# A change to a kernel

A Trainium2 kernel in raw Bass. Each change is traced through the code before it is run; then its result is given, and at the end why.

## The inputs

From the reference program:

~~~python
kernel_name = 'mk_gnn_preln_d1_gnn_r32_7c4d70'
_drawn_inputs = setup_inputs
def setup_inputs(seed: int=0):
    np.random.seed(seed)
    _w = jnp.asarray
    def _rec_inputs():
        import jax
        import jax.numpy as jnp
        _gk = jax.random.key(seed)
        x = -0.000202 + 1 * jax.random.normal(jax.random.fold_in(_gk, 1), (3125, 128), jnp.float32)
        _s = jax.random.randint(jax.random.fold_in(_gk, 2), (50000,), 0, 3125, jnp.int32)
        _d = jax.random.randint(jax.random.fold_in(_gk, 3), (50000,), 0, 3125, jnp.int32)
        _loop = jnp.arange(3125, dtype=jnp.int32)
        src = jnp.concatenate([_s, _d, _loop])
        dst = jnp.concatenate([_d, _s, _loop])
        _o = jnp.argsort(dst, stable=True)
        src = src[_o]
        dst = dst[_o]
        edge_attr_3 = -3.57403e-05 + 0.999761 * jax.random.normal(jax.random.fold_in(_gk, 12), (103125, 3), jnp.float32)
        return (x, src, dst, edge_attr_3)
    x, src, dst, edge_attr_3 = _rec_inputs()
    def _L0_gnn_setup():
        import jax, jax.numpy as jnp
        import numpy as np
        N_NODES = 50000
        N_EDGES = 50000
        IN_FEAT = 128
        INTER_DIM = 128
        OUT_FEAT = 128
        EDGE_DIM = 3
        LEAKY_SLOPE = 0.01
        key = jax.random.key(seed)
        k = jax.random.split(key, 7)
        h = jax.random.normal(k[0], (N_NODES, IN_FEAT), dtype=jnp.float32)
        edge_w = jax.random.normal(k[1], (N_EDGES, EDGE_DIM), dtype=jnp.float32)
        W1 = jax.random.normal(k[2], (INTER_DIM, IN_FEAT + EDGE_DIM), dtype=jnp.float32) * 0.1
        W2 = jax.random.normal(k[3], (OUT_FEAT, IN_FEAT + INTER_DIM), dtype=jnp.float32) * 0.1
        b2 = jax.random.normal(k[4], (OUT_FEAT,), dtype=jnp.float32) * 0.01
        src = jax.random.randint(k[5], (N_EDGES,), 0, N_NODES, dtype=jnp.int64) if jax.config.jax_enable_x64 else jax.random.randint(k[5], (N_EDGES,), 0, N_NODES, dtype=jnp.int32)
        dst = jax.random.randint(k[6], (N_EDGES,), 0, N_NODES, dtype=src.dtype)
        return {'h': h, 'edge_w': edge_w, 'W1': W1, 'W2': W2, 'b2': b2, 'src': src, 'dst': dst}
    _L0_gnn_all = _L0_gnn_setup()
    _L0_gnn_in = {k: v for k, v in _L0_gnn_all.items() if k in ('W1', 'W2', 'b2')}
    del _L0_gnn_all
    return {'x': x, 'src': src, 'dst': dst, 'edge_attr_3': edge_attr_3, 'L0_gnn_W1': _L0_gnn_in['W1'], 'L0_gnn_W2': _L0_gnn_in['W2'], 'L0_gnn_b2': _L0_gnn_in['b2']}
def setup_inputs(seed=0):
    import zlib
    import numpy as np
    out = dict(_drawn_inputs(seed))
    spreads = {}
    factors = {'edge_attr_3': 4.252, 'L0_gnn_b2': 8.0}
    for name, (base, spread) in spreads.items():
        noise = np.random.default_rng([zlib.crc32(name.encode()), seed]).standard_normal(out[name].shape)
        drawn = base * np.exp(spread * noise) if base else spread * noise
        out[name] = jnp.asarray(drawn.astype(out[name].dtype))
    for name, factor in factors.items():
        out[name] = (out[name] * factor).astype(out[name].dtype)
    return out
~~~

## The kernel

This version passes the check below. Lines that stand in the diff are not repeated here, as marked.

~~~python
import numpy as np
P = 128
NODES, EDGES, EDIM = 3125, 103125, 3
F = 128
SLOPE, EPS = 0.01, 1e-5
TPG = 8
GROUP = TPG * P
GROUPS = -(-EDGES // GROUP)
DMA_TILES = TPG - 1
LAST_STAGED = GROUPS + 1
KE = TPG * EDIM
TILES = -(-NODES // P)
FULL = NODES // P
REST = NODES - FULL * P
TPC = 5
CHUNKS = TILES // TPC
NPAD = TILES * P
WIN = 64
SHIFT = 6
assert NPAD >= NODES + 1 + WIN - 1
BANK = 512
SLOT_CREDIT = 2
def build(nc, x, src_cols, src_last, dst_cols, dst_rows, edge_rows, w1a, w1b, w2a, w2b, b2, proj, src_narrow, out):
    import concourse.bass as bass
    from concourse import mybir
    from contextlib import ExitStack
    fp32, bf16, i32, i16 = mybir.dt.float32, mybir.dt.bfloat16, mybir.dt.int32, mybir.dt.int16
    ALU, ACT, AX = mybir.AluOpType, mybir.ActivationFunctionType, mybir.AxisListType
    ds = bass.ds
    with ExitStack() as ctx:
        def sb(name, shape, dt=fp32):
            return ctx.enter_context(nc.sbuf_tensor(name, shape, dt))
        def sem(name):
            return ctx.enter_context(nc.semaphore(name))
        x_sb = sb("x_sb", [P, TILES, F])
        norm = sb("norm", [P, TILES, F])
        h_t = sb("h_t", [F, NPAD])
        p_sb = sb("p_sb", [P, TILES, F])
        u_sb = sb("u_sb", [P, TILES, F])
        stats = sb("stats", [P, TILES, 6])
        mv = sb("mv", [P, TILES, 2])
        std = sb("std", [P, TILES])
# ... lines 43 to 53 stand in the diff
        dst_f = sb("dst_f", [P, GROUPS * TPG])
        dst_g = sb("dst_g", [GROUPS, GROUP], i32)
        span = sb("span", [GROUPS, 2], i32)
        trips = sb("trips", [GROUPS, 2], i32)
        meta = sb("meta", [1, GROUPS, 2], i32)
        columns = sb("columns", [P, NPAD])
        idx = sb("idx", [P, 2, TPG], i32)
        ring = sb("ring", [P, 2, TPG, F])
        edge_t = sb("edge_t", [KE, 2, P])
        t_sb = sb("t_sb", [P, 2, TPG, F])
        t_rest = sb("t_rest", [P, 2, TPG, F])
        t_low = sb("t_low", [P, 2, TPG, F], bf16)
        hot = sb("hot", [P, 2, TPG, WIN], bf16)
        hot_x = sb("hot_x", [P, TPG, WIN], bf16)
        ones_b = sb("ones_b", [P, P], bf16)
        sums = sb("sums", [F, 2, NPAD])
        last_i = sb("last_i", [GROUPS, P], i32)
        last_n = sb("last_n", [GROUPS, P], i16)
        src_all = sb("src_all", [P, 2, P], i16)
        node_of = sb("node_of", [P, TILES, P], i16)
        hot_t = sb("hot_t", [P, 2, TILES, P], bf16)
# ... lines 75 to 82 stand in the diff
        flat = ps[:, :, :].rearrange("p b c -> p (b c)")
        edge_ps = flat[:, 0:DMA_TILES * F]
        last_ps = [ps[:, 2, 0:F], ps[:, 3, 0:F]]
        sum_ps = [flat[:, 4 * BANK:4 * BANK + 2 * WIN], flat[:, 5 * BANK:5 * BANK + 2 * WIN]]
        sum_x = flat[:, 4 * BANK + 2 * P:4 * BANK + 2 * P + 2 * WIN]
        low_ps = flat[:, 6 * BANK:8 * BANK]
# ... lines 89 to 103 stand in the diff
        parts0, rest1, parts1, parts2 = sem("parts0"), sem("rest1"), sem("parts1"), sem("parts2")
        staged = sem("staged")
        pool_tick = sem("pool_tick")
        gathered = [sem("gathered0"), sem("gathered1")]
        edge_in = [sem("edge_in0"), sem("edge_in1")]
        src_all_in = [sem("src_all_in0"), sem("src_all_in1")]
        edge_done, filled, picked, last_filled, hott_ready = (
            sem("edge_done"), sem("filled"), sem("picked"), sem("last_filled"), sem("hott_ready"))
        low_done, t_ready, rest_ready, parts_ready, hot_ready = (
            sem("low_done"), sem("t_ready"), sem("rest_ready"), sem("parts_ready"), sem("hot_ready"))
# ... lines 114 to 120 stand in the diff
        x_rows = x[0:FULL * P, :].rearrange("(t p) f -> p t f", p=P)
        @block.sync
        def _(sp):
            for c in range(CHUNKS):
                t1 = min((c + 1) * TPC, FULL)
# ... lines 126 to 140 stand in the diff
            def load_sources(g, s):
# ... lines 142 to 147 stand in the diff
                sp.wait_ge(hott_ready, g - 1)
                load_sources(g, s)
            with sp.Fori(1, (GROUPS - 1) // 2) as i:
                for s in range(2):
                    load_group(i * 2 + s, s)
            load_group(GROUPS - 1, 0)
            for c in range(CHUNKS):
                sp.wait_ge(fin_done, c + 1)
                t1 = min((c + 1) * TPC, FULL)
                sp.dma_start(out_rows[:, c * TPC:t1, :], res[:, c * TPC:t1, :]).then_inc(out_done, 16)
            sp.dma_start(out[FULL * P:NODES, :], res[0:REST, FULL, :]).then_inc(out_done, 16)
            sp.wait_ge(out_done, 16 * (CHUNKS + 1))
# ... lines 160 to 175 stand in the diff
            pool.wait_ge(proj_out, 16 * CHUNKS)
            def gather(g, s):
                pool.wait_ge(staged, g + 1)
                pool.sem_inc(pool_tick, 1)
                pool.wait_ge(filled, g + 1)
                pool.sem_inc(pool_tick, 1)
                for t in range(DMA_TILES):
                    nc.gpsimd.indirect_dma_start(
                        ring[:, s, t, :], None, proj,
                        bass.IndirectOffsetOnAxis(ap=idx[:, s, t:t + 1], axis=0),
                        compute_op=ALU.add).then_inc(gathered[s], 16)
            gather(0, 0)
            gather(1, 1)
            with pool.Fori(1, (GROUPS - 1) // 2) as i:
                for s in range(2):
                    gather(i * 2 + s, s)
# ... lines 192 to 220 stand in the diff
                               edge_ps).then_inc(filled, 1)
            def fill_last(g, s):
                act.wait_ge(picked, g + 1)
                nc.scalar.copy(ring[:, s, DMA_TILES, :], last_ps[s]).then_inc(last_filled, 1)
            def low(g, s, uses):
                act.wait_ge(last_filled, g + 1)
                act.wait_ge(gathered[s], uses * 16 * DMA_TILES)
                if not (isinstance(g, int) and g == 0):
                    act.wait_ge(t_ready, g)
                nc.scalar.mul(low_ps, ring[:, s].rearrange("p t f -> p (t f)"), SLOPE).then_inc(low_done, 1)
            def refill(g, s):
                act.wait_ge(t_ready, g - 1)
                fill(g, s)
# ... lines 234 to 252 stand in the diff
                low(i * 2 + 2, 0, i + 2)
# ... lines 254 to 259 stand in the diff
                tiles = slice(c * TPC, (c + 1) * TPC)
                dve.wait_ge(std_done, c + 1)
                nc.vector.reciprocal(rstd[:, tiles], std[:, tiles]).then_inc(rstd_done, 1)
                dve.wait_ge(rstd_done, c + 1)
                for t in range(c * TPC, (c + 1) * TPC):
                    nc.vector.tensor_scalar(norm[:, t, :], x_sb[:, t, :], mv[:, t, 0:1], rstd[:, t:t + 1],
                                            ALU.subtract, ALU.mult).then_inc(norm_done, 1)
            for c in range(CHUNKS):
                dve.wait_ge(x_in[c], 32 if c == CHUNKS - 1 else 16)
                for t in range(c * TPC, (c + 1) * TPC):
                    nc.vector.bn_stats(stats[:, t, :], x_sb[:, t, :]).then_inc(stats_done, 1)
                dve.wait_ge(stats_done, (c + 1) * TPC)
                for t in range(c * TPC, (c + 1) * TPC):
                    last = nc.vector.bn_aggr(mv[:, t, :], stats[:, t, :])
# ... lines 274 to 280 stand in the diff
            dve.wait_ge(span_done, 2)
            nc.vector.tensor_tensor(span[:, 0:1], span[:, 1:2], trips[:, 0:1], ALU.subtract).then_inc(dif_done, 1)
            dve.wait_ge(dif_done, 1)
# ... lines 284 to 294 stand in the diff
                    columns[:, ds(at, WIN)].unsqueeze(1).to_broadcast([P, TPG, WIN]), ALU.is_equal)
# ... lines 296 to 328 stand in the diff
                msgs, low = ring[:, s].rearrange("p t f -> p (t f)"), low_ps
                whole, rest, least = (a[:, s].rearrange("p t f -> p (t f)") for a in (t_sb, t_rest, t_low))
                dve.wait_ge(sums_ready, g + SLOT_CREDIT - 1)
                dve.wait_ge(low_done, g + 1)
                nc.vector.tensor_tensor(whole, msgs, low, ALU.max).then_inc(t_ready, 1)
                if restage:
                    stage(g + 2, s)
                dve.wait_ge(t_ready, g + 1)
                nc.vector.tensor_tensor(rest, whole, upper(whole), ALU.subtract).then_inc(rest_ready, 1)
                dve.wait_ge(rest_ready, g + 1)
                nc.vector.tensor_tensor(least, rest, upper(rest), ALU.subtract).then_inc(parts_ready, 1)
                if not first:
                    dve.wait_ge(sums_ready, g + SLOT_CREDIT)
                    dve.wait_ge(summed, g + SLOT_CREDIT - 1)
                    accumulate(sum_ps[1 - s], dve.snap(prev_reg, min_val=0, max_val=NODES)).then_inc(summed, 1)
                with dve.If(more > 0):
                    dve.reg_mov(at_reg, base)
                    with dve.Fori(0, more):
                        dve.reg_add(at_reg, at_reg, WIN)
                        at = dve.snap(at_reg, min_val=0, max_val=NODES)
                        dve.reg_add(extra_reg, extra_reg, 1)
                        extras = dve.snap(extra_reg)
                        one_hot(hot_x[:, :, :], g, at).then_inc(xhot_ready, 1)
                        dve.wait_ge(summed, g + SLOT_CREDIT)
                        dve.wait_ge(xsums_ready, extras)
                        accumulate(sum_x, at).then_inc(xsummed, 1)
                        dve.wait_ge(xsummed, extras)
                dve.reg_mov(prev_reg, base)
                if not last:
                    following = dve.value_load(meta[0:1, ds(g + 1, 1), 0], min_val=0, max_val=NODES)
                    if first:
                        one_hot(hot[:, 1 - s], g + 1, following).then_inc(hot_ready, 1)
                    else:
                        dve.wait_ge(sums_ready, g + SLOT_CREDIT)
                        one_hot(hot[:, 1 - s], g + 1, following).then_inc(hot_ready, 1)
                    dve.reg_mov(base_reg, following)
                if sources:
                    dve.wait_ge(picked, g + 2)
                    one_hot_sources(g + 3, 1 - s, uses)
            group(0, 0, 2, first=True)
            with dve.Fori(0, (GROUPS - 5) // 2) as i:
                group(i * 2 + 1, 1, i + 3)
                group(i * 2 + 2, 0, i + 3)
            group(GROUPS - 4, 1, (GROUPS + 1) // 2)
            group(GROUPS - 3, 0, 0, sources=False)
            group(GROUPS - 2, 1, 0, restage=False, sources=False)
            group(GROUPS - 1, 0, 0, restage=False, sources=False, last=True)
            dve.wait_ge(sums_ready, GROUPS + SLOT_CREDIT)
            dve.wait_ge(summed, GROUPS - 1 + SLOT_CREDIT)
            accumulate(sum_ps[(GROUPS - 1) % 2], dve.snap(base_reg, min_val=0, max_val=NODES)).then_inc(summed, 1)
            dve.wait_ge(degree_ps, 1)
# ... lines 380 to 401 stand in the diff
                    t = c * TPC + j
# ... lines 403 to 417 stand in the diff
                for lo, hi in ((0, BANK), (BANK, DMA_TILES * F)):
                    last = nc.tensor.matmul(edge_ps[:, lo:hi], edge_t[:, s, :], diag[:, lo:hi], start=True, stop=True)
                last.then_inc(edge_done, 1)
            def pick(s):
                for c in range(TILES):
                    for part in range(3):
# ... lines 424 to 448 stand in the diff
                for t in range(TPG):
                    parts = (upper(t_sb[:, s, t, :]), upper(t_rest[:, s, t, :]), t_low[:, s, t, :])
                    for n, part in enumerate(parts):
                        nc.tensor.matmul(dst[:, 0:WIN], part, one_hots[:, t, :],
                                         start=(t == 0 and n == 0), stop=(t == TPG - 1 and n == 2))
                for t in range(TPG):
                    last = nc.tensor.matmul(dst[:, WIN:2 * WIN], ones_b[:, :], one_hots[:, t, :],
                                            start=(t == 0), stop=(t == TPG - 1))
                return last
            extra_reg = pe.alloc_register("pe_extra_reg")
            pe.reg_mov(extra_reg, 0)
            def group(g, s):
                more = pe.value_load(meta[0:1, ds(g, 1), 1], min_val=0, max_val=NODES >> SHIFT)
                pe.wait_ge(summed, g + SLOT_CREDIT - 1)
                pe.wait_ge(hot_ready, g + 1)
                pe.wait_ge(parts_ready, g + 1)
                products(sum_ps[s], s, hot[:, s]).then_inc(sums_ready, 1)
                with pe.If(more > 0):
                    with pe.Fori(0, more):
                        pe.reg_add(extra_reg, extra_reg, 1)
                        extras = pe.snap(extra_reg)
                        pe.wait_ge(xhot_ready, extras)
                        products(sum_x, s, hot_x[:, :, :]).then_inc(xsums_ready, 1)
            def next_rows(g, s, uses):
                pe.wait_ge(filled, g)
                pe.wait_ge(last_filled, g - 1)
                pe.wait_ge(edge_in[s], uses * 16)
# ... lines 476 to 492 stand in the diff
                    pe.wait_ge(fin_done, c - 2)
                for j in range(TPC):
                    t = c * TPC + j
                    last = nc.tensor.matmul(wide[c % 3][:, j * P:(j + 1) * P], sums[:, 0, t * P:(t + 1) * P], w2b_sb[:, :],
                                            start=True, stop=True)
                last.then_inc(fin_ps, 1)
def kernel(x, src, dst, edge_attr_3, L0_gnn_W1, L0_gnn_W2, L0_gnn_b2):
    import concourse.bacc as bacc
    from concourse import mybir
    from concourse.bass_utils import run_bass_kernel_spmd
    x, src, dst, edge = (np.asarray(a) for a in (x, src, dst, edge_attr_3))
    w1, w2, b2 = (np.asarray(a) for a in (L0_gnn_W1, L0_gnn_W2, L0_gnn_b2))
    src_pad = np.zeros((LAST_STAGED + 1) * GROUP, src.dtype)
    src_pad[:EDGES] = src
    dst_pad = np.full(GROUPS * GROUP, NODES, dst.dtype)
    dst_pad[:EDGES] = dst
    edge_pad = np.zeros((GROUPS * GROUP, EDIM), edge.dtype)
    edge_pad[:EDGES] = edge
    arrays = {
        "x": x,
        "src_cols": np.ascontiguousarray(src_pad.reshape(-1, P).T),
        "src_last": np.ascontiguousarray(src_pad[:GROUPS * GROUP].reshape(GROUPS, TPG, P)[:, TPG - 1]),
        "dst_cols": np.ascontiguousarray(dst_pad.reshape(-1, P).T),
        "dst_rows": dst_pad.reshape(GROUPS, GROUP),
        "edge_rows": np.ascontiguousarray(edge_pad.reshape(GROUPS, TPG, P, EDIM).transpose(0, 1, 3, 2).reshape(GROUPS, KE, P)),
        "w1a": np.ascontiguousarray(w1[:, :F].T),
        "w1b": np.ascontiguousarray(w1[:, F:].T),
        "w2a": np.ascontiguousarray(w2[:, :F].T),
        "w2b": np.ascontiguousarray(w2[:, F:].T),
        "b2": b2.reshape(1, F),
    }
    nc = bacc.Bacc("TRN2", target_bir_lowering=False, num_devices=1)
    args = [nc.dram_tensor(k, a.shape, mybir.dt.from_np(a.dtype), kind="ExternalInput").ap() for k, a in arrays.items()]
    proj = nc.dram_tensor("proj", (NPAD, F), mybir.dt.float32, kind="Internal").ap()
    src_narrow = nc.dram_tensor("src_narrow", (GROUPS, P), mybir.dt.int16, kind="Internal").ap()
    out = nc.dram_tensor("out", (NODES, F), mybir.dt.float32, kind="ExternalOutput").ap()
    build(nc, *args, proj, src_narrow, out)
    result = run_bass_kernel_spmd(nc, [arrays], core_ids=[0])
    return result.results[0]["out"]
~~~

## The check

Each version is built for the chip and then run in the instruction-level simulator with its race detector on. The run must end, and the outputs must be finite and agree with the reference within bounds. A version can fail by a data race, a semaphore race, a deadlock, NaN or inf, wrong values, a read of memory that it has not written, or a refusal by the build. The simulator fills memory that was never written with NaN and refuses most reads of bytes that still belong to an earlier tile. The race detector takes semaphore waits and drains, with what follows from them, as order. Queue order serves between TensorE's matmuls and transposes, except in the row-tile case below; on another engine it does not order a compute instruction's write after an earlier compute instruction's read, whatever the distance. It also counts as data races, when nothing orders them, two engines on one PSUM bank and 32-partition quadrant, reads included; two matmuls from different row tiles of one tiling mode into one bank and quadrant; and two Pool instructions in which different Q7 cores both read or both write the same 16 partitions, the cores being counted from each operand's start partition. A wait on an engine's compute instruction covers its earlier compute instructions. Most reads of SBUF or PSUM bytes last written under another tensor's name are refused, padding included.

## Change 1, to the kernel above

~~~diff
--- before.py
+++ after.py
@@ -43,11 +43,10 @@
         rstd = sb("rstd", [P, TILES])
         eps = sb("eps", [P, 1])
         ident = sb("ident", [P, P])
-        ones = sb("ones", [P, P])
         w1a_sb = sb("w1a_sb", [F, F])
         w2a_sb = sb("w2a_sb", [F, F])
         w2b_sb = sb("w2b_sb", [F, F])
-        b2_sb = sb("b2_sb", [1, F])
+        b2_all = sb("b2_all", [P, F])
         w1b_diag = sb("w1b_diag", [KE, TPG, F])
         src_sb = sb("src_sb", [P, (LAST_STAGED + 1) * TPG], i32)
         dst_i = sb("dst_i", [P, GROUPS * TPG], i32)
@@ -75,8 +74,8 @@
         p_parts = sb("p_parts", [P, TILES, 3, F], bf16)
         degree = sb("degree", [P, TILES])
         inv_degree = sb("inv_degree", [P, TILES])
+        p_rest = norm
         res = norm
-        p_rest = norm
         def upper(a):
             return a.bitcast(bf16).rearrange("p (f h) -> p f h", h=2)[:, :, 1]
         ps = ctx.enter_context(nc.psum_tensor("ps", [P, 8, BANK], fp32))
@@ -89,15 +88,15 @@
         wide = [flat[:, 2 * b * BANK:2 * b * BANK + TPC * P] for b in range(4)]
         x_in = [sem(f"x_in{c}") for c in range(CHUNKS)]
         rest_zero = sem("rest_zero")
-        consts = sem("consts")
+        early, consts = sem("early"), sem("consts")
         diag_zero = sem("diag_zero")
-        w_in = sem("w_in")
+        w1_in, w2_in, b2_in = sem("w1_in"), sem("w2_in"), sem("b2_in")
         diag_in = sem("diag_in")
         src_in, dst_in, dstg_in = sem("src_in"), sem("dst_in"), sem("dstg_in")
         stats_done, mv_done, std_done, rstd_done = sem("stats_done"), sem("mv_done"), sem("std_done"), sem("rstd_done")
         norm_done, turned, h_done = sem("norm_done"), sem("turned"), sem("h_done")
         proj_ps, proj_sb, proj_out = sem("proj_ps"), sem("proj_sb"), sem("proj_out")
-        u_ps, u_done = sem("u_ps"), sem("u_done")
+        u_ps, u_done, u_biased = sem("u_ps"), sem("u_done"), sem("u_biased")
         span_done, dif_done, trips_done, meta_in, dstf_done = (
             sem("span_done"), sem("dif_done"), sem("trips_done"), sem("meta_in"), sem("dstf_done"))
         narrow_in, narrowed, narrow_out = sem("narrow_in"), sem("narrowed"), sem("narrow_out")
@@ -114,7 +113,9 @@
         sums_ready, summed = sem("sums_ready"), sem("summed")
         xhot_ready, xsums_ready, xsummed = sem("xhot_ready"), sem("xsums_ready"), sem("xsummed")
         degree_ps, degree_done, inv_done = sem("degree_ps"), sem("degree_done"), sem("inv_done")
-        fin_ps, fin_sum, fin_done, out_done = sem("fin_ps"), sem("fin_sum"), sem("fin_done"), sem("out_done")
+        fin_ps, fin_mean, fin_sum, fin_done, out_done = sem("fin_ps"), sem("fin_mean"), sem("fin_sum"), sem("fin_done"), sem("out_done")
+        U_STEPS = -(-TILES // 4)
+        U_FIRST = 4
         block = ctx.enter_context(nc.Block())
         proj_rows = proj.rearrange("(t p) f -> p t f", p=P)
         out_rows = out[0:FULL * P, :].rearrange("(t p) f -> p t f", p=P)
@@ -126,15 +127,15 @@
                 sp.dma_start(x_sb[:, c * TPC:t1, :], x_rows[:, c * TPC:t1, :]).then_inc(x_in[c], 16)
             sp.wait_ge(rest_zero, 1)
             sp.dma_start(x_sb[0:REST, FULL, :], x[FULL * P:NODES, :]).then_inc(x_in[CHUNKS - 1], 16)
+            sp.dma_start(last_i[:, :], src_last).then_inc(narrow_in, 16)
             sp.dma_start(src_sb[:, :], src_cols).then_inc(src_in, 16)
             for s in range(2):
                 sp.dma_start(edge_t[:, s, :], edge_rows[s]).then_inc(edge_in[s], 16)
-            sp.dma_start(last_i[:, :], src_last).then_inc(narrow_in, 16)
-            sp.wait_ge(trips_done, 2)
-            sp.dma_start(meta[:, :, :], trips[:, :]).then_inc(meta_in, 16)
-            for c in range(CHUNKS):
-                sp.wait_ge(proj_sb, c + 1)
-                sp.dma_start(proj_rows[:, c * TPC:(c + 1) * TPC, :], p_sb[:, c * TPC:(c + 1) * TPC, :]).then_inc(proj_out, 16)
+            sp.wait_ge(diag_zero, 1)
+            for t in range(TPG):
+                sp.dma_start(w1b_diag[t * EDIM:(t + 1) * EDIM, t, :], w1b).then_inc(diag_in, 16)
+            sp.dma_start(dst_g[:, :], dst_rows).then_inc(dstg_in, 16)
+            sp.dma_start(dst_i[:, :], dst_cols).then_inc(dst_in, 16)
             sp.wait_ge(narrowed, 1)
             sp.dma_start(src_narrow, last_n[:, :]).then_inc(narrow_out, 16)
             sp.wait_ge(narrow_out, 16)
@@ -142,6 +143,11 @@
                 sp.dma_start(src_all[:, s, :], src_narrow[ds(g, 1), :].to_broadcast([P, P])).then_inc(src_all_in[s], 16)
             load_sources(0, 0)
             load_sources(1, 1)
+            for c in range(CHUNKS):
+                sp.wait_ge(proj_sb, c + 1)
+                sp.dma_start(proj_rows[:, c * TPC:(c + 1) * TPC, :], p_sb[:, c * TPC:(c + 1) * TPC, :]).then_inc(proj_out, 16)
+            sp.wait_ge(trips_done, 2)
+            sp.dma_start(meta[:, :, :], trips[:, :]).then_inc(meta_in, 16)
             def load_group(g, s):
                 sp.wait_ge(edge_done, g - 1)
                 sp.dma_start(edge_t[:, s, :], edge_rows[ds(g, 1)].rearrange("a k e -> (a k) e")).then_inc(edge_in[s], 16)
@@ -160,16 +166,15 @@
         @block.gpsimd
         def _(pool):
             nc.gpsimd.memset(x_sb[:, FULL, :], 0.0).then_inc(rest_zero, 1)
-            nc.gpsimd.memset(eps[:, :], EPS).then_inc(consts, 1)
-            nc.gpsimd.memset(ident[:, :], 0.0).then_inc(consts, 1)
-            nc.gpsimd.memset(ones[:, :], 1.0).then_inc(consts, 1)
-            pool.wait_ge(consts, 3)
+            nc.gpsimd.memset(eps[:, :], EPS).then_inc(early, 1)
+            nc.gpsimd.memset(ident[:, :], 0.0).then_inc(early, 1)
+            pool.wait_ge(early, 2)
             nc.gpsimd.affine_select(out=ident[:, :], in_=ident[:, :], compare_op=ALU.not_equal, fill=1.0,
-                                    base=0, pattern=[[-1, P]], channel_multiplier=1).then_inc(consts, 1)
+                                    base=0, pattern=[[-1, P]], channel_multiplier=1).then_inc(early, 1)
             nc.gpsimd.memset(w1b_diag[:, :, :], 0.0).then_inc(diag_zero, 1)
+            nc.gpsimd.iota(node_of[:, :, :], pattern=[[P, TILES], [0, P]], base=0, channel_multiplier=1,
+                           allow_small_or_imprecise_dtypes=True).then_inc(consts, 1)
             nc.gpsimd.iota(columns[:, :], pattern=[[1, NPAD]], base=0, channel_multiplier=0,
-                           allow_small_or_imprecise_dtypes=True).then_inc(consts, 1)
-            nc.gpsimd.iota(node_of[:, :, :], pattern=[[P, TILES], [0, P]], base=0, channel_multiplier=1,
                            allow_small_or_imprecise_dtypes=True).then_inc(consts, 1)
             nc.gpsimd.memset(ones_b[:, :], 1.0).then_inc(consts, 1)
             nc.gpsimd.memset(sums[:, :, :], 0.0).then_inc(consts, 1)
@@ -192,29 +197,38 @@
             gather(GROUPS - 1, 0)
         @block.scalar
         def _(act):
-            def evacuate(c):
-                act.wait_ge(turned, c + 1)
-                nc.scalar.activation(h_t[:, c * TPC * P:(c + 1) * TPC * P], wide[c % 2], ACT.Relu).then_inc(h_done, 1)
-                act.wait_ge(proj_ps, c + 1)
-                nc.scalar.copy(p_sb[:, c * TPC:(c + 1) * TPC, :].rearrange("p t f -> p (t f)"), wide[2 + c % 2]).then_inc(proj_sb, 1)
-            for dst, source in ((w1a_sb, w1a), (w2a_sb, w2a), (w2b_sb, w2b)):
-                act.dma_start(dst[:, :], source).then_inc(w_in, 16)
-            act.dma_start(b2_sb[:, :], b2).then_inc(w_in, 16)
-            act.dma_start(dst_g[:, :], dst_rows).then_inc(dstg_in, 16)
-            act.dma_start(dst_i[:, :], dst_cols).then_inc(dst_in, 16)
-            act.wait_ge(diag_zero, 1)
-            for t in range(TPG):
-                act.dma_start(w1b_diag[t * EDIM:(t + 1) * EDIM, t, :], w1b).then_inc(diag_in, 16)
-            act.wait_ge(consts, 8)
-            for c in range(CHUNKS):
+            def inverse_std(c):
                 tiles = slice(c * TPC, (c + 1) * TPC)
                 act.wait_ge(mv_done, c + 1)
                 nc.scalar.activation(std[:, tiles], mv[:, tiles, 1], ACT.Sqrt, bias=eps[:, 0:1]).then_inc(std_done, 1)
-                if c >= 1:
-                    evacuate(c - 1)
-            evacuate(CHUNKS - 1)
-            def split_parts(which, source, done):
-                nc.scalar.copy(p_parts[:, :, which, :], source[:, :, :]).then_inc(done, 1)
+            act.dma_start(w1a_sb[:, :], w1a).then_inc(w1_in, 16)
+            act.wait_ge(early, 3)
+            inverse_std(0)
+            act.dma_start(w2a_sb[:, :], w2a).then_inc(w2_in, 16)
+            act.dma_start(w2b_sb[:, :], w2b).then_inc(w2_in, 16)
+            act.dma_start(b2_all[:, :], b2.to_broadcast([P, F])).then_inc(b2_in, 16)
+            inverse_std(1)
+            PART_LAG = 3
+            for c in range(CHUNKS + PART_LAG):
+                if c < CHUNKS:
+                    act.wait_ge(turned, c + 1)
+                    nc.scalar.activation(h_t[:, c * TPC * P:(c + 1) * TPC * P], wide[c % 2], ACT.Relu).then_inc(h_done, 1)
+                    if c + 2 < CHUNKS:
+                        inverse_std(c + 2)
+                    tiles = slice(c * TPC, (c + 1) * TPC)
+                    projected = wide[2 + c % 2].rearrange("p (t f) -> p t f", f=F)
+                    act.wait_ge(proj_ps, c + 1)
+                    nc.scalar.copy(p_sb[:, tiles, :], projected).then_inc(proj_sb, 1)
+                    nc.scalar.copy(p_parts[:, tiles, 0, :], projected).then_inc(parts0, 1)
+                if c >= PART_LAG:
+                    n = c - PART_LAG
+                    tiles = slice(n * TPC, (n + 1) * TPC)
+                    act.wait_ge(rest1, n + 1)
+                    nc.scalar.copy(p_parts[:, tiles, 1, :], p_rest[:, tiles, :]).then_inc(parts1, 1)
+            def keep_u(n):
+                k = min(4, TILES - 4 * n)
+                act.wait_ge(u_ps, n + 1)
+                nc.scalar.copy(u_sb[:, 4 * n:4 * n + k, :], ps[:, 6 + n % 2, 0:k * P].rearrange("p (t f) -> p t f", t=k)).then_inc(u_done, 1)
             def fill(g, s):
                 act.wait_ge(edge_done, g + 1)
                 nc.scalar.copy(ring[:, s, 0:DMA_TILES, :].rearrange("p t f -> p (t f)"),
@@ -234,19 +248,17 @@
                 fill_last(g, s)
             fill(0, 0)
             fill(1, 1)
-            act.wait_ge(proj_sb, CHUNKS)
-            split_parts(0, p_sb, parts0)
-            act.wait_ge(rest1, 1)
-            split_parts(1, p_rest, parts1)
-            for n in range(-(-TILES // 4)):
-                k = min(4, TILES - 4 * n)
-                act.wait_ge(u_ps, n + 1)
-                nc.scalar.copy(u_sb[:, 4 * n:4 * n + k, :], ps[:, 6 + n % 2, 0:k * P].rearrange("p (t f) -> p t f", t=k)).then_inc(u_done, 1)
+            for n in range(U_FIRST):
+                keep_u(n)
             fill_last(0, 0)
+            for n in range(U_FIRST, U_STEPS):
+                keep_u(n)
+            act.wait_ge(u_done, U_STEPS)
+            low(0, 0, 1)
+            act.wait_ge(t_ready, 1)
+            fill(2, 0)
             fill_last(1, 1)
-            act.wait_ge(u_done, -(-TILES // 4))
-            low(0, 0, 1)
-            refill(2, 0)
+            fill_last(2, 0)
             with act.Fori(0, (GROUPS - 3) // 2) as i:
                 low(i * 2 + 1, 1, i + 1)
                 refill(i * 2 + 3, 1)
@@ -254,6 +266,12 @@
                 refill(i * 2 + 4, 0)
             low(GROUPS - 2, 1, (GROUPS - 1) // 2)
             low(GROUPS - 1, 0, (GROUPS + 1) // 2)
+            act.wait_ge(inv_done, 1)
+            for c in range(CHUNKS):
+                act.wait_ge(fin_ps, c + 1)
+                for j in range(TPC):
+                    part = wide[c % 3][:, j * P:(j + 1) * P]
+                    nc.scalar.mul(part, part, inv_degree[:, c * TPC + j:c * TPC + j + 1]).then_inc(fin_mean, 1)
         @block.vector
         def _(dve):
             def normalize(c):
@@ -274,7 +292,33 @@
                 last.then_inc(mv_done, 1)
                 if c >= 1:
                     normalize(c - 1)
+                if c == 1:
+                    dve.wait_ge(narrow_in, 16)
+                    nc.vector.tensor_copy(last_n[:, :], last_i[:, :]).then_inc(narrowed, 1)
             normalize(CHUNKS - 1)
+            def stage(g, s):
+                nc.vector.tensor_copy(idx[:, s, :], src_sb[:, ds(g * TPG, TPG)]).then_inc(staged, 1)
+            dve.wait_ge(src_in, 16)
+            stage(0, 0)
+            stage(1, 1)
+            for c in range(CHUNKS + 1):
+                if c < CHUNKS:
+                    tiles = slice(c * TPC, (c + 1) * TPC)
+                    dve.wait_ge(turned, c + 1)
+                    dve.wait_ge(proj_sb, c + 1)
+                    dve.wait_ge(parts0, c + 1)
+                    nc.vector.tensor_tensor(p_rest[:, tiles, :], p_sb[:, tiles, :], p_parts[:, tiles, 0, :], ALU.subtract).then_inc(rest1, 1)
+                if c >= 1:
+                    tiles = slice((c - 1) * TPC, c * TPC)
+                    dve.wait_ge(parts1, c)
+                    nc.vector.tensor_tensor(p_parts[:, tiles, 2, :], p_rest[:, tiles, :], p_parts[:, tiles, 1, :], ALU.subtract).then_inc(parts2, 1)
+            def one_hot_sources(g, s, uses):
+                dve.wait_ge(src_all_in[s], uses * 16)
+                nc.vector.tensor_tensor(hot_t[:, s], src_all[:, s, :].unsqueeze(1).to_broadcast([P, TILES, P]),
+                                        node_of[:, :, :], ALU.is_equal).then_inc(hott_ready, 1)
+            dve.wait_ge(consts, 1)
+            for g in range(2):
+                one_hot_sources(g, g, 1)
             dve.wait_ge(dstg_in, 16)
             nc.vector.tensor_reduce(trips[:, 0:1], dst_g[:, :], AX.X, ALU.min).then_inc(span_done, 1)
             nc.vector.tensor_reduce(span[:, 1:2], dst_g[:, :], AX.X, ALU.max).then_inc(span_done, 1)
@@ -284,11 +328,6 @@
             nc.vector.tensor_scalar(trips[:, 1:2], span[:, 0:1], SHIFT, None, ALU.logical_shift_right).then_inc(trips_done, 2)
             dve.wait_ge(dst_in, 16)
             nc.vector.tensor_copy(dst_f[:, :], dst_i[:, :]).then_inc(dstf_done, 1)
-            dve.wait_ge(narrow_in, 16)
-            nc.vector.tensor_copy(last_n[:, :], last_i[:, :]).then_inc(narrowed, 1)
-            dve.wait_ge(src_in, 16)
-            def stage(g, s):
-                nc.vector.tensor_copy(idx[:, s, :], src_sb[:, ds(g * TPG, TPG)]).then_inc(staged, 1)
             def one_hot(dst, g, at):
                 return nc.vector.tensor_tensor(
                     dst, dst_f[:, ds(g * TPG, TPG)].unsqueeze(2).to_broadcast([P, TPG, WIN]),
@@ -296,33 +335,24 @@
             def accumulate(source, at):
                 part = sums[:, :, ds(at, WIN)]
                 return nc.vector.tensor_tensor(part, part, source.rearrange("p (a w) -> p a w", a=2), ALU.add)
-            def one_hot_sources(g, s, uses):
-                dve.wait_ge(src_all_in[s], uses * 16)
-                nc.vector.tensor_tensor(hot_t[:, s], src_all[:, s, :].unsqueeze(1).to_broadcast([P, TILES, P]),
-                                        node_of[:, :, :], ALU.is_equal).then_inc(hott_ready, 1)
             prev_reg = dve.alloc_register("prev_reg")
             base_reg = dve.alloc_register("base_reg")
             extra_reg = dve.alloc_register("extra_reg")
             at_reg = dve.alloc_register("at_reg")
-            stage(0, 0)
-            stage(1, 1)
-            dve.wait_ge(parts0, 1)
-            dve.wait_ge(turned, CHUNKS)
-            nc.vector.tensor_tensor(p_rest[:, :, :], p_sb[:, :, :], p_parts[:, :, 0, :], ALU.subtract).then_inc(rest1, 1)
-            dve.wait_ge(parts1, 1)
-            nc.vector.tensor_tensor(p_parts[:, :, 2, :], p_rest[:, :, :], p_parts[:, :, 1, :], ALU.subtract).then_inc(parts2, 1)
             dve.wait_ge(dstf_done, 1)
             dve.wait_ge(meta_in, 16)
-            dve.wait_ge(consts, 8)
+            dve.wait_ge(consts, 4)
             dve.sem_inc(summed, SLOT_CREDIT)
-            for g in range(2):
-                one_hot_sources(g, g, 1)
             first = dve.value_load(meta[0:1, 0:1, 0], min_val=0, max_val=NODES)
             one_hot(hot[:, 0], 0, first).then_inc(hot_ready, 1)
             dve.reg_mov(base_reg, first)
             dve.reg_mov(extra_reg, 0)
             dve.wait_ge(picked, 1)
             one_hot_sources(2, 0, 2)
+            dve.wait_ge(b2_in, 16)
+            dve.wait_ge(u_done, U_STEPS)
+            nc.vector.tensor_tensor(u_sb[:, :, :], u_sb[:, :, :], b2_all[:, :].unsqueeze(1).to_broadcast([P, TILES, F]),
+                                    ALU.add).then_inc(u_biased, 1)
             def group(g, s, uses, first=False, restage=True, sources=True, last=False):
                 base = dve.snap(base_reg, min_val=0, max_val=NODES)
                 more = dve.value_load(meta[0:1, ds(g, 1), 1], min_val=0, max_val=NODES >> SHIFT)
@@ -380,22 +410,18 @@
             nc.vector.tensor_scalar(degree[:, :], low_ps[:, 0:TILES], 1.0, None, ALU.max).then_inc(degree_done, 1)
             dve.wait_ge(degree_done, 1)
             nc.vector.reciprocal(inv_degree[:, :], degree[:, :]).then_inc(inv_done, 1)
-            dve.wait_ge(inv_done, 1)
+            dve.wait_ge(u_biased, 1)
             for c in range(CHUNKS):
                 tiles = slice(c * TPC, (c + 1) * TPC)
-                dve.wait_ge(fin_ps, c + 1)
-                for j in range(TPC):
-                    t = c * TPC + j
-                    part = wide[c % 3][:, j * P:(j + 1) * P]
-                    nc.vector.scalar_tensor_tensor(part, part, inv_degree[:, t:t + 1], u_sb[:, t, :], ALU.mult, ALU.add).then_inc(fin_sum, 1)
-                dve.wait_ge(fin_sum, (c + 1) * TPC)
-                nc.vector.scalar_tensor_tensor(res[:, tiles, :].rearrange("p t f -> p (t f)"), wide[c % 3], 0.0,
+                rows = wide[c % 3]
+                dve.wait_ge(fin_mean, (c + 1) * TPC)
+                nc.vector.tensor_tensor(rows, rows, u_sb[:, tiles, :].rearrange("p t f -> p (t f)"), ALU.add).then_inc(fin_sum, 1)
+                dve.wait_ge(fin_sum, c + 1)
+                nc.vector.scalar_tensor_tensor(res[:, tiles, :].rearrange("p t f -> p (t f)"), rows, 0.0,
                                                x_sb[:, tiles, :].rearrange("p t f -> p (t f)"), ALU.max, ALU.add).then_inc(fin_done, 1)
         @block.tensor
         def _(pe):
-            pe.wait_ge(consts, 8)
-            pe.wait_ge(w_in, 64)
-            for c in range(CHUNKS):
+            def turn(c):
                 if c >= 2:
                     pe.wait_ge(h_done, c - 1)
                 for j in range(TPC):
@@ -403,15 +429,21 @@
                     pe.wait_ge(norm_done, t + 1)
                     last = nc.tensor.transpose(wide[c % 2][:, j * P:(j + 1) * P], norm[:, t, :], ident[:, :])
                 last.then_inc(turned, 1)
+            pe.wait_ge(early, 3)
+            turn(0)
+            pe.wait_ge(w1_in, 16)
+            for c in range(CHUNKS):
+                if c + 1 < CHUNKS:
+                    turn(c + 1)
                 pe.wait_ge(h_done, c + 1)
                 if c >= 2:
                     pe.wait_ge(proj_sb, c - 1)
+                    pe.wait_ge(parts0, c - 1)
                 for j in range(TPC):
                     t = c * TPC + j
                     last = nc.tensor.matmul(wide[2 + c % 2][:, j * P:(j + 1) * P], h_t[:, t * P:(t + 1) * P], w1a_sb[:, :],
                                             start=True, stop=True)
                 last.then_inc(proj_ps, 1)
-            pe.wait_ge(proj_sb, CHUNKS)
             def edge_part(s):
                 diag = w1b_diag[:, :, :].rearrange("k t f -> k (t f)")
                 nc.tensor.matmul(last_ps[s], edge_t[:, s, :], diag[:, DMA_TILES * F:TPG * F], start=True, stop=False)
@@ -424,25 +456,35 @@
                         last = nc.tensor.matmul(last_ps[s], hot_t[:, s, c, :], p_parts[:, c, part, :],
                                                 start=False, stop=(c == TILES - 1 and part == 2))
                 last.then_inc(picked, 1)
-            pe.wait_ge(diag_in, 16 * TPG)
-            for s in range(2):
-                pe.wait_ge(edge_in[s], 16)
-                if s == 1:
-                    pe.wait_ge(filled, 1)
-                edge_part(s)
-            for n in range(-(-TILES // 4)):
+            def own_part(n):
                 if n >= 2:
                     pe.wait_ge(u_done, n - 1)
                 for j in range(min(4, TILES - 4 * n)):
                     t = 4 * n + j
-                    dst = ps[:, 6 + n % 2, j * P:(j + 1) * P]
-                    nc.tensor.matmul(dst, h_t[:, t * P:(t + 1) * P], w2a_sb[:, :], start=True, stop=False)
-                    last = nc.tensor.matmul(dst, ones[0:1, :], b2_sb[:, :], start=False, stop=True)
+                    last = nc.tensor.matmul(ps[:, 6 + n % 2, j * P:(j + 1) * P], h_t[:, t * P:(t + 1) * P], w2a_sb[:, :],
+                                            start=True, stop=True)
                 last.then_inc(u_ps, 1)
-            pe.wait_ge(parts2, 1)
-            for s in range(2):
-                pe.wait_ge(hott_ready, s + 1)
-                pick(s)
+            pe.wait_ge(diag_in, 16 * TPG)
+            pe.wait_ge(edge_in[0], 16)
+            edge_part(0)
+            pe.wait_ge(edge_in[1], 16)
+            pe.wait_ge(filled, 1)
+            edge_part(1)
+            pe.wait_ge(parts0, CHUNKS)
+            pe.wait_ge(w2_in, 32)
+            for n in range(U_FIRST):
+                own_part(n)
+            pe.wait_ge(parts2, CHUNKS)
+            pe.wait_ge(hott_ready, 1)
+            pick(0)
+            pe.wait_ge(filled, 2)
+            pe.wait_ge(last_filled, 1)
+            pe.wait_ge(edge_in[0], 32)
+            edge_part(0)
+            for n in range(U_FIRST, U_STEPS):
+                own_part(n)
+            pe.wait_ge(hott_ready, 2)
+            pick(1)
             pe.wait_ge(meta_in, 16)
             pe.sem_inc(sums_ready, SLOT_CREDIT)
             def products(dst, s, one_hots):
@@ -476,17 +518,19 @@
                 edge_part(s)
                 pe.wait_ge(hott_ready, g + 1)
                 pick(s)
+            pe.wait_ge(hott_ready, 3)
+            pick(0)
+            group(0, 0)
             with pe.Fori(0, (GROUPS - 3) // 2) as i:
-                for s in range(2):
-                    next_rows(i * 2 + s + 2, s, i + 2)
-                    group(i * 2 + s, s)
-            next_rows(GROUPS - 1, 0, (GROUPS + 1) // 2)
-            group(GROUPS - 3, 0)
+                next_rows(i * 2 + 3, 1, i + 2)
+                group(i * 2 + 1, 1)
+                next_rows(i * 2 + 4, 0, i + 3)
+                group(i * 2 + 2, 0)
             group(GROUPS - 2, 1)
             group(GROUPS - 1, 0)
             pe.wait_ge(summed, GROUPS + SLOT_CREDIT)
             for t in range(TILES):
-                last = nc.tensor.matmul(low_ps[:, t:t + 1], sums[0:1, 1, t * P:(t + 1) * P], ones[0:1, 0:1], start=True, stop=True)
+                last = nc.tensor.transpose(low_ps[:, t:t + 1], sums[0:1, 1, t * P:(t + 1) * P], ident[0:1, 0:1])
             last.then_inc(degree_ps, 1)
             for c in range(CHUNKS):
                 if c >= 3:
~~~

### Trace

1. Hunks in order.
- Tiles: `ones` and `b2_sb` go, `b2_all` [P,F] comes; `p_rest = norm` moves.
- Semaphores: `early`, `w1_in`, `w2_in`, `b2_in`, `u_biased`, `fin_mean` added, `w_in` dropped; `U_STEPS` and `U_FIRST` set.
- SP queue: `last_i` earlier; `w1b_diag`, `dst_g`, `dst_i` loads moved here from ACT; `proj` and `meta` stores after the source loads.
- Pool: early constants split off; `node_of` iota first.
- ACT: std, relu, projection and p_parts pipelined per chunk; `keep_u` split around `fill_last`; final `mul` by inv_degree.
- DVE: narrowing at c==1, chunked residues, earlier hot sources, b2 added to `u_sb`, new tail.
- PE: `turn` one chunk ahead, `own_part` split, group 2's edge part and pick peeled, degree by transpose.

2. Constants: GROUPS=101, TILES=25, CHUNKS=5, U_STEPS=7. PSUM: wide[b] is banks 2b and 2b+1; edge_ps 0-1; last_ps 2 and 3; sum_ps 4 and 5; low_ps 6-7. SBUF shrinks by 512 bytes per partition.

3. Can the front pipeline deadlock? ACT does std 0 and 1 up front, needing mv_done 1 and 2. DVE at c=1 posts mv_done 2 before normalize(0), which needs std_done 1. PE at c=0 runs `turn(1)`, needing normalize(1), so std_done 2, already issued. ACT at c=0 after turned 1 does std 2, needing mv_done 3, posted at DVE c=2 before normalize(1). `turn(2)` at PE c=1 needs std_done 3 and h_done 1, both before ACT's `proj_ps` 1 wait. At the end, `turn(4)` needs std_done 5, which ACT c=2 posts ahead of its proj_ps wait. No cycle. The narrowing at DVE c==1 waits only for `last_i`, issued by SP before any wait on DVE.

4. PSUM in that pipeline: `turn(2)` overwrites wide[0] after h_done 1. The projection at c=2 overwrites wide[2] after proj_sb 1 and parts0 1, covering both ACT reads. Both readers of it are on ACT.

5. Does `p_rest` (norm) overwrite rows PE still reads? DVE waits turned c+1, which covers the transposes of chunk c. It also waits proj_sb and parts0 for its two inputs. ACT's second part waits rest1 n+1; the third waits parts1 c. DVE at c=1 waits parts1 1, posted at ACT c=3, which needs turned 4 and proj_ps 4; those need nothing later from DVE than normalize. ACT c=5 waits rest1 3, and DVE reaches that after parts1 1. Closed.

6. Constants. `early` counts eps 1, ident 2, affine_select 3; ACT and PE wait 3. `consts` counts node_of 1, columns 2, ones_b 3, sums 4; DVE waits 1 before the first hot sources and 4 before `one_hot`. PE no longer waits on consts: who orders its read of `ones_b`? `products` follows hot_ready 1, posted by DVE after consts 4. The increments are all Pool's, in one order.

7. DMA counts: w2_in waits 32 for two loads; diag_in 128 for eight; w1_in and b2_in 16 for one. `w1b_diag` loads follow diag_zero. `b2.to_broadcast([P, F])` broadcasts a [1,F] DRAM row, and a DMA source may repeat. SP reaches `narrowed` before `proj`; DVE reaches trips after hot sources 0 and 1, whose src_all loads SP issued before waiting on trips. No cycle.

8. PE after the projection. `edge_part(0)` overwrites banks 0-2; h_done 5 covers relu reads of wide[0] and wide[1]. `edge_part(1)` waits filled 1. `own_part(0)` writes bank 6 after parts0 5; step n waits u_done n-1, so the same bank is drained. Pick 0 waits parts2 5 and hott 1. The peeled edge part of group 2 waits filled 2, last_filled 1, edge_in[0] 32. SP's load_group(2,0) needs edge_done 1 and hott_ready 1, after meta. ACT reaches last_filled 1 after keep_u 0 to 3, whose matmuls PE issued earlier. Bank 2's accumulation starts with the edge matmul and the later pick adds; the own parts between touch only banks 6 and 7.

9. Then own_part 4 to 6, pick(1) with hott 2, pick(0) for group 2 with hott 3. DVE makes hot source 2 after picked 1, before its u_done 7 wait. ACT posts u_done 7, then `low(0, 0, 1)` overwrites banks 6-7 after waiting that. DVE adds b2 after u_done 7 and b2_in, then enters group 0. t_ready 1 lets ACT fill(2,0) into ring slot 0, then fill_last(1,1) on picked 2 and fill_last(2,0) on picked 3. The last two need nothing from group 0. Does that reordering disturb counts? last_filled runs 1, 2, 3 for groups 0, 1, 2; filled likewise.

10. Steady loop: PE group(0), then i=0 gives next_rows(3,1,2), group 1, next_rows(4,0,3), group 2; edge_in[1] 32 and edge_in[0] 48 match second and third uses. next_rows(3) needs hott 4 from DVE group 0, which waits only picked 2 for it. next_rows(4) needs hott 5 from DVE group 1, which waits sums_ready 3 and picked 3, both already posted. With extra windows in group 1, DVE waits for PE group 1, whose preceding next_rows(3) asks only hott 4. Middle i=24: rows 51, group 49, rows 52, group 50. Last i=48: rows 99, group 97, rows 100, group 98; then groups 99 and 100. All 101 are covered once.

11. Degree: transpose of sums[0:1,1,128 columns] with a [1,1] identity gives [128,1] fp32 in bank 6, after summed 103. The Trainium skill, in its tensor engine page, gives out = in.T @ identity, so the value is the count. Fp32 avoids the pairing that narrower transposes have in PSUM.

12. Tail: ACT waits inv_done and fin_ps c+1, scales five column blocks in place with a [P,1] scale, an operand the Trainium skill allows ACTIVATE per partition. DVE waits fin_mean 5(c+1), adds `u_sb` (u_biased waited), one PSUM input only, then waits fin_sum c+1. Can ACT's chunk c+1 share a bank with DVE's chunk c? They are in different bank pairs. PE reuses wide[0] at c=3 after fin_done 1. sum_ps banks 4-5 are free by summed 103. inv_degree is applied before bias and own part, so the formula stands.

13. Nothing found stays open. The riskiest new access is ACT's `low(0, 0, 1)` into banks 6-7 right after the split own parts; `act.wait_ge(u_done, U_STEPS)` closes it. The peeled edge part on bank 2 is closed by last_filled 1. A pass is expected, with some remaining doubt over the one-row transpose and the builder.

Verdict before the run: it passes the check (chance of passing: 87 in 100).

### Result

The version passed the check.

## Why change 1 passed

A near version deadlocked:

~~~text
DeadlockException: Deadlock detected!
simulate(): machine quiescent with 25 timeline(s) still parked — deadlock:
  core 0 I-1314: parked on SemWait { wait: SyncWait { sync_type: semaphore, id: 122, ant_name: Some("h_done"), wait_mode: sem_ge_imm, wait_value: Some(3), wait_reg: None }, receive_overhead_ns: 12 }
  core 0 I-160: parked on SemWait { wait: SyncWait { sync_type: semaphore, id: 125, ant_name: Some("proj_out"), wait_mode: sem_ge_imm, wait_value: Some(80), wait_reg: None }, receive_overhead_ns: 8 }
[cut]
~~~

From that version to this one:

~~~diff
--- before.py
+++ after.py
@@ -209,5 +209,6 @@
             act.dma_start(b2_all[:, :], b2.to_broadcast([P, F])).then_inc(b2_in, 16)
             inverse_std(1)
-            for c in range(CHUNKS + 1):
+            PART_LAG = 3
+            for c in range(CHUNKS + PART_LAG):
                 if c < CHUNKS:
                     act.wait_ge(turned, c + 1)
@@ -220,7 +221,8 @@
                     nc.scalar.copy(p_sb[:, tiles, :], projected).then_inc(proj_sb, 1)
                     nc.scalar.copy(p_parts[:, tiles, 0, :], projected).then_inc(parts0, 1)
-                if c >= 1:
-                    tiles = slice((c - 1) * TPC, c * TPC)
-                    act.wait_ge(rest1, c)
+                if c >= PART_LAG:
+                    n = c - PART_LAG
+                    tiles = slice(n * TPC, (n + 1) * TPC)
+                    act.wait_ge(rest1, n + 1)
                     nc.scalar.copy(p_parts[:, tiles, 1, :], p_rest[:, tiles, :]).then_inc(parts1, 1)
             def keep_u(n):
~~~

The place most exposed is ACT's wait on `rest1` inside the front pipeline. DVE posts its first `rest1` only after `normalize(CHUNKS - 1)`, which needs `std_done` 5. ACT issues `inverse_std(4)` at c=2, through `if c + 2 < CHUNKS`. With `PART_LAG = 3` the first `act.wait_ge(rest1, n + 1)` falls at c=3, so `std_done` 5 is already on its way and DVE can go on.

The near version waited `act.wait_ge(rest1, c)` from c=1, before `inverse_std(4)`. ACT waits for `rest1` 1, DVE for `std_done` 5, and that stands behind ACT's own wait: a cycle. The message fits: an instruction parked on `h_done` ≥ 3 is likely PE at c=2, since ACT's third relu stands behind the same wait. The one on `proj_out` ≥ 80 is likely Pool's `pool.wait_ge(proj_out, 16 * CHUNKS)`, downstream. The parked ACT and DVE instructions lie in the cut part, so the pair is read from the code.

The deciding rule comes from the code: in-order queues must not wait on work that needs something later on the same queue. A lag of 2 would also put the wait after `inverse_std(4)`; not run.

On a chip. No chip run of this version is shown, and a pass in the simulator leaves that open.

The trace in hindsight. The forecast was right. Steps 3 and 5 together decide it: step 3 places `std_done` 5 at ACT c=2, step 5 places the first `parts1` at c=3. Neither states that `rest1` 1 needs `std_done` 5, and step 13 names another access as the riskiest.

Step 9: "The last two need nothing from group 0" is false; both `fill_last` calls stand behind `act.wait_ge(t_ready, 1)`, posted by DVE's group 0.

Step 10: "waits only picked 2 for it" is false; `one_hot_sources(3, 1, 2)` also waits `src_all_in[1]` 32. "asks only hott 4" is false; `next_rows(3, 1, 2)` also waits `filled` 3, `last_filled` 2 and `edge_in[1]` 32.

The simulator pass settles step 13's doubts about the one-row transpose and the build.

To carry over. When a software pipeline puts a lagged stage's wait into an in-order queue, check that everything the awaited engine needs before its post has been issued earlier on that queue, at the exact trip where the first wait falls.
